# First residual add moved from the feed-forward phase into the attention phase's normalise step, with the group-ordered sum stored in DRAM and four rotating input groups in the second phase

A Trainium2 kernel in raw Bass, reviewed for correctness before it was run.

## The reference

~~~python
import numpy as np
import jax
import jax.numpy as jnp
def _softmax(x, axis=-1):
    return jax.nn.softmax(x, axis=axis)
def _gelu(x):
    return jax.nn.gelu(x, approximate=True)
def _silu(x):
    return jax.nn.silu(x)
def _sigmoid(x):
    return jax.nn.sigmoid(x)
def _layernorm(x, axis=-1, eps=1e-05):
    m = jnp.mean(x, axis=axis, keepdims=True)
    v = jnp.var(x, axis=axis, keepdims=True)
    return (x - m) / jnp.sqrt(v + eps)
def _scatter_add(tgt, idx, src, axis=0):
    return tgt.at[idx].add(src)
def _segment_sum(src, seg, n):
    return jax.ops.segment_sum(src, seg, n)
kernel_name = 'mk_xattn_ffn_d1_seqx_r2_380688'
def setup_inputs(seed: int=0):
    np.random.seed(seed)
    _w = jnp.asarray
    def _rec_inputs():
        import jax
        import jax.numpy as jnp
        _rk = jax.random.key(seed)
        x = 7.22e-05 + 1 * jax.random.normal(jax.random.fold_in(_rk, 1), (8, 512, 1024), jnp.float32)
        _lenS = 512 - jax.random.randint(jax.random.fold_in(_rk, 7), (8,), 0, max(1, 512 // 4) + 1, jnp.int32)
        _lenS2 = 512 - jax.random.randint(jax.random.fold_in(_rk, 8), (8,), 0, max(1, 512 // 4) + 1, jnp.int32)
        _ctx_512P = jax.random.normal(jax.random.fold_in(_rk, 11), (8, 16, 256), jnp.float32)
        _ctx_512c = jax.random.dirichlet(jax.random.fold_in(_rk, 511), 0.3 * jnp.ones((16,), jnp.float32), (8, 512))
        _ctx_512t = jnp.einsum('bsk,bkd->bsd', _ctx_512c, _ctx_512P)
        _ctx_512t = _ctx_512t * jax.lax.rsqrt(jnp.mean(jnp.square(_ctx_512t)) + 1e-12) * 0.953939
        ctx_512 = -0.000514642 + 1.00011 * (_ctx_512t + 0.3 * jax.random.normal(jax.random.fold_in(_rk, 611), (8, 512, 256), jnp.float32))
        return (x, ctx_512)
    x, ctx_512 = _rec_inputs()
    def _L0_xattn_setup():
        import jax, jax.numpy as jnp
        import numpy as np
        import math
        NUM_Q_HEADS = 32
        NUM_KV_HEADS = 8
        key = jax.random.key(seed)
        k1, k2, k3 = jax.random.split(key, 3)
        B, S, E = (2, 1024, 1024)
        kv_E = NUM_KV_HEADS * (E // NUM_Q_HEADS)
        q = jax.random.normal(k1, (B, S, E), dtype=jnp.float32)
        k = jax.random.normal(k2, (B, S, kv_E), dtype=jnp.float32)
        v = jax.random.normal(k3, (B, S, kv_E), dtype=jnp.float32)
        return {'q': q, 'k': k, 'v': v}
    _L0_xattn_all = _L0_xattn_setup()
    _L0_xattn_in = {k: v for k, v in _L0_xattn_all.items() if k in ()}
    del _L0_xattn_all
    def _L0_ffn_setup():
        import jax, jax.numpy as jnp
        import numpy as np
        B, T, D = (4, 512, 1024)
        N, S, H = (8, 8, 8)
        ETA = 1.0
        key = jax.random.key(seed)
        ks = jax.random.split(key, 9)
        return {'x': jax.random.normal(ks[0], (B, T, D), jnp.float32), 'select_weight': jax.random.normal(ks[1], (N, D, S), jnp.float32) / D, 'select_mean_diff': jax.random.normal(ks[2], (N, D), jnp.float32) / D, 'imp_center': jax.random.normal(ks[3], (N,), jnp.float32), 'imp_slope': jax.random.normal(ks[4], (N,), jnp.float32) * 5.0, 'lora_update': jax.random.normal(ks[5], (N, D, H), jnp.float32) * 0.02, 'lora_degen': jax.random.normal(ks[6], (N, D, H), jnp.float32) * 0.02, 'bias_w': jax.random.normal(ks[7], (N, D), jnp.float32) * 0.02, 'debias_w': jax.random.normal(ks[8], (N, D), jnp.float32) * 0.02}
    _L0_ffn_all = _L0_ffn_setup()
    _L0_ffn_in = {k: v for k, v in _L0_ffn_all.items() if k in ('select_weight', 'select_mean_diff', 'imp_center', 'imp_slope', 'lora_update', 'lora_degen', 'bias_w', 'debias_w')}
    del _L0_ffn_all
    return {'x': x, 'ctx_512': ctx_512, 'L0_ffn_select_weight': _L0_ffn_in['select_weight'], 'L0_ffn_select_mean_diff': _L0_ffn_in['select_mean_diff'], 'L0_ffn_imp_center': _L0_ffn_in['imp_center'], 'L0_ffn_imp_slope': _L0_ffn_in['imp_slope'], 'L0_ffn_lora_update': _L0_ffn_in['lora_update'], 'L0_ffn_lora_degen': _L0_ffn_in['lora_degen'], 'L0_ffn_bias_w': _L0_ffn_in['bias_w'], 'L0_ffn_debias_w': _L0_ffn_in['debias_w']}
def reference(x, ctx_512, L0_ffn_select_weight, L0_ffn_select_mean_diff, L0_ffn_imp_center, L0_ffn_imp_slope, L0_ffn_lora_update, L0_ffn_lora_degen, L0_ffn_bias_w, L0_ffn_debias_w):
    import jax
    import jax.numpy as jnp
    def _L0_xattn_ref(q, k, v):
        import jax, jax.numpy as jnp
        import numpy as np
        import math
        NUM_Q_HEADS = 32
        NUM_KV_HEADS = 8
        B, S, E = q.shape
        H, KV = (NUM_Q_HEADS, NUM_KV_HEADS)
        D = E // H
        G = H // KV
        scale = math.sqrt(D)
        qh = q.reshape(B, S, KV, G, D).transpose(0, 2, 3, 1, 4)
        kh = k.reshape(B, S, KV, D).transpose(0, 2, 1, 3)
        vh = v.reshape(B, S, KV, D).transpose(0, 2, 1, 3)
        scores = jnp.einsum('bkgsd,bktd->bkgst', qh, kh) / scale
        weights = jax.nn.softmax(scores, axis=-1)
        out = jnp.einsum('bkgst,bktd->bkgsd', weights, vh)
        return out.transpose(0, 3, 1, 2, 4).reshape(B, S, E)
    def _L0_ffn_ref(x, select_weight, select_mean_diff, imp_center, imp_slope, lora_update, lora_degen, bias_w, debias_w):
        import jax, jax.numpy as jnp
        import numpy as np
        B, T, D = (4, 512, 1024)
        N, S, H = (8, 8, 8)
        ETA = 1.0
        x_diff = x[:, None, :, :] - select_mean_diff[None, :, None, :]
        x_diff = x_diff / jnp.linalg.norm(x_diff, axis=3, keepdims=True)
        cont = jnp.einsum('nds,bntd->bnts', select_weight, x_diff) ** 2
        score = cont.sum(axis=-1)
        gate = jax.nn.sigmoid(imp_slope[None, :, None] * (score - imp_center[None, :, None]))
        sel_scale = gate.max(axis=1)[..., None]
        sel_idx = gate.argmax(axis=1)
        debias = jnp.take(debias_w, sel_idx, axis=0)
        bias = jnp.take(bias_w, sel_idx, axis=0)
        upd = jnp.take(lora_update, sel_idx, axis=0)
        dgn = jnp.take(lora_degen, sel_idx, axis=0)
        x_debias = x - debias
        mod_x = jnp.einsum('btdh,btd->bth', upd, x_debias)
        degen_up = jnp.einsum('btdh,bth->btd', dgn, mod_x)
        mod_x_bias = ETA * (bias + degen_up)
        return (1.0 - sel_scale) * x + sel_scale * mod_x_bias
    x = x + _L0_xattn_ref(_layernorm(x, axis=-1), ctx_512, ctx_512)
    x = x + _L0_ffn_ref(_layernorm(x, axis=-1), L0_ffn_select_weight, L0_ffn_select_mean_diff, L0_ffn_imp_center, L0_ffn_imp_slope, L0_ffn_lora_update, L0_ffn_lora_degen, L0_ffn_bias_w, L0_ffn_debias_w)
    return x
_drawn_inputs = setup_inputs
def setup_inputs(seed=0):
    import zlib
    import numpy as np
    out = dict(_drawn_inputs(seed))
    spreads = {}
    factors = {'L0_ffn_bias_w': 3.508, 'L0_ffn_debias_w': 64.0}
    for name, (base, spread) in spreads.items():
        noise = np.random.default_rng([zlib.crc32(name.encode()), seed]).standard_normal(out[name].shape)
        drawn = base * np.exp(spread * noise) if base else spread * noise
        out[name] = jnp.asarray(drawn.astype(out[name].dtype))
    for name, factor in factors.items():
        out[name] = (out[name] * factor).astype(out[name].dtype)
    return out
~~~

## The kernel before

This version passed the check below.

Parts that the change does not touch are left out, as marked.

~~~python
import concourse.bass as bass
from concourse import mybir
from contextlib import ExitStack
def xattn_ffn(nc: bass.Bass, x, ctx_in, sel_w, sel_mu, imp_center, imp_slope, lora_up, lora_dn,
              bias_w, debias_w, out):
    f32, f16 = mybir.dt.float32, mybir.dt.float16
    ALU = mybir.AluOpType
    ACT = mybir.ActivationFunctionType
    AX = mybir.AxisListType
    P = 128
    B, S, E = x.shape
    CE = ctx_in.shape[2]
    D = 32
    KV = CE // D
    G = E // D // KV
    ST = S // P
    CB = CE // P
    NX, _, NS = sel_w.shape
    EC = E // P
    UNITS = B * KV
    TILES = B * ST
    EPS = 1e-5
    UP = 16.0
    EXP_SCALE = 1.0 / (UP * UP * D ** 0.5)
    SHIFT_UNIT = 4096.0
    NP3 = 3 * D
    STACK = NP3 + 1
    NE = NX * NS
    WC = 2 * NE + NX
    ONE_ROW = 96
    assert NE + NX <= ONE_ROW and G * D == P and S == 512 and NE + NX <= P
    q_scr = nc.dram_tensor("q_split", [B, 2, KV, P, S], f16, kind="Internal").ap()
    k_scr = nc.dram_tensor("k_split", [B, 2, CB, P, S], f16, kind="Internal").ap()
    o_scr = nc.dram_tensor("attended", [B, S, G, KV, D], f32, kind="Internal").ap()
    def wait(eng, sem, count):
        if not isinstance(count, int) or count > 0:
            eng.wait_ge(sem, count)
    with ExitStack() as keep:
        sem = lambda name: keep.enter_context(nc.semaphore(name))
        ident = keep.enter_context(nc.sbuf_tensor("ident", [P, P], f32))
        ones = keep.enter_context(nc.sbuf_tensor("ones", [P, P], f32))
        power = keep.enter_context(nc.sbuf_tensor("power", [P, 1], f32))
        consts_set, ident_set = sem("consts_set"), sem("ident_set")
        SLOTS = 4
        q_stack = keep.enter_context(nc.sbuf_tensor("q_stack", [STACK, SLOTS, G, S], f16))
        k_stack = keep.enter_context(nc.sbuf_tensor("k_stack", [STACK, SLOTS, S], f16))
        q_high = keep.enter_context(nc.sbuf_tensor("q_high", [P, SLOTS, S], f16))
        k_high = keep.enter_context(nc.sbuf_tensor("k_high", [P, SLOTS, S], f16))
        s_in = [sem(f"s_in{i}") for i in range(SLOTS)]
        m_in = [sem(f"m_in{i}") for i in range(SLOTS)]
        rows_set = sem("rows_set")
        def load_unit(sp, u):
            b, h, slot = u // KV, u % KV, u % SLOTS
            c, rows = h * D // P, slice(h * D % P, h * D % P + D)
            sp.dma_start(q_high[:, slot], q_scr[b, 0, h]).then_inc(m_in[slot], 16)
            for g in range(G):
                sp.dma_start(k_high[g * D:(g + 1) * D, slot], k_scr[b, 0, c, rows]).then_inc(m_in[slot], 16)
            for row, part in enumerate((0, 0, 1)):
                sp.dma_start(q_stack[row * D:(row + 1) * D, slot],
                             q_scr[b, part, h].rearrange("(g d) s -> d g s", d=D)).then_inc(s_in[slot], 16)
            for row, part in enumerate((0, 1, 0)):
                sp.dma_start(k_stack[row * D:(row + 1) * D, slot], k_scr[b, part, c, rows]).then_inc(s_in[slot], 16)
        xa0 = keep.enter_context(nc.sbuf_tensor("xa0", [P, ST, E], f32))
        at0 = keep.enter_context(nc.sbuf_tensor("at0", [P, ST, E], f32))
        GROUPS = 3
        t_in = [sem(f"t_in{i}") for i in range(GROUPS * ST)]
        x_tiles = x.rearrange("b (t p) e -> (b t) p e", p=P)
        a_tiles = o_scr.rearrange("b (t p) g h d -> (b t) p (g h d)", p=P)
        kb = lambda name, shape: keep.enter_context(nc.sbuf_tensor(name, shape, f32))
        sel_sb = kb("sel_sb", [P, NX, EC, NS])
        upd_sb = kb("upd_sb", [P, NX, EC, NS])
        deg_sb = kb("deg_sb", [P, NX, EC, NS])
        deg_cols = kb("deg_cols", [P, EC, NE])
        mu_sb = kb("mu_sb", [P, NX, EC])
        deb_sb = kb("deb_sb", [P, NX, EC])
        w_all = kb("w_all", [P, EC, WC])
        down = kb("down", [P, E])
        mix = kb("mix", [P, ST, P])
        prod_mem = kb("prod_mem", [P, 2 * KV * P])
        prod = prod_mem[:, 0:3 * NX * NS * EC].rearrange("p (k n s c) -> p k n s c", k=3, n=NX, s=NS)
        c_part = kb("c_part", [P, WC + 2 * NX])
        cst = kb("cst", [P, WC + 2 * NX])
        neg_slope = kb("neg_slope", [P, NX])
        rank = kb("rank", [P, NX])
        w_in, zeroed, prep, folded = sem("w_in"), sem("zeroed"), sem("prep"), sem("folded")
        down_turned, down_copied, cst_done = sem("down_turned"), sem("down_copied"), sem("cst_done")
        with ExitStack() as own:
            sb = lambda name, shape, dt: own.enter_context(nc.sbuf_tensor(name, shape, dt))
            BANKS, SUMS = 3, 3
            row_max = sb("row_max", [P, 2, G * ST], f32)
            shift = sb("shift", [G * ST, 2, P], f16)
            v_in = sb("v_in", [P, 2, ST, D], f32)
            probs = sb("probs", [P, 2, ST, G, S], f32)
            sums = sb("sums", [P, SUMS, G, S], f32)
            den_t = sb("den_t", [P, S], f32)
            inv = sb("inv", [P, 2, S // D], f32)
            o_t = sb("o_t", [P, 2, S], f32)
            HALF = KV // 2
            o_all = sb("o_all", [P, 2, S // D, HALF, D], f32)
            xin, xn = xa0[:, 0:2], xa0[:, 2:4]
            cin = sb("cin", [P, 2, CE], f32)
            q_parts = prod_mem[:].bitcast(f16).rearrange("p (l h s) -> p l h s", l=2, h=KV)
            k_parts = sb("k_parts", [P, 2, CB, 2 * P], f16)
            stats = sb("stats", [P, 2, 2, 6], f32)
            mv = sb("mv", [P, 2, 2], f32)
            var_eps = sb("var_eps", [P, 2], f32)
            rstd = sb("rstd", [P, 2], f32)
            neg_mean = sb("neg_mean1", [P, 2], f32)
            s_ps = own.enter_context(nc.psum_tensor("s_ps", [P, G, S], f32))
            st_ps = own.enter_context(nc.psum_tensor("st_ps", [P, BANKS, S], f32))
            o_ps = own.enter_context(nc.psum_tensor("o_ps", [P, S], f32))
            shift_in = [sem("shift_in0"), sem("shift_in1")]
            v_sem = [sem("v_in0"), sem("v_in1")]
            a_out = [sem("a_out0"), sem("a_out1")]
            max_scored, reduced, max_turned = sem("max_scored"), sem("reduced"), sem("max_turned")
            shift_made, scored, exped, pv_done = sem("shift_made"), sem("scored"), sem("exped"), sem("pv_done")
            front_done, back_done, den_done = sem("front_done"), sem("back_done"), sem("den_done")
            x_in = [sem("x_in0"), sem("x_in1")]
            stats_done, mv_done, var_ready = sem("stats_done"), sem("mv_done"), sem("var_ready")
            rstd_done, xn_done = sem("rstd_done"), sem("xn_done")
            centred = sem("centred")
            turned, high_done, low_done = sem("turned"), sem("high_done"), sem("low_done")
            split_out = sem("split_out")
            o_taken, den_taken, inv_made, o_made = sem("o_taken"), sem("den_taken"), sem("inv_made"), sem("o_made")
            block = own.enter_context(nc.Block())
            NSC = ST * G
            AHEAD = 2
            live = lambda u: 0 <= u < UNITS
            FIRST, PIECES = ST + 1, 3
            tile_of = lambda u: (u + AHEAD) // 2 + FIRST
            whole = lambda n: FIRST <= n < TILES
            filled = [("part", n, i) for n in range(FIRST) for i in range(PIECES)]
            for u in range(-AHEAD, UNITS + 2):
# ... lines 134 to 143 left out
            KEPT = {"score": 2, "max": 2, "den": 3, "part": 6}
# ... lines 145 to 154 left out
            def _(pool):
# ... lines 156 to 177 left out
                for n in range(NX):
                    pool.memset(rank[:, n:n + 1], float(NX - n)).then_inc(zeroed, 1)
                pool.wait_ge(zeroed, 3 + NX)
                pool.memset(down[ONE_ROW:ONE_ROW + 1, :], 1.0).then_inc(zeroed, 1)
                pool.wait_ge(zeroed, 4 + NX)
                def normalise(u):
                    half, h = u // HALF % 2, u % HALF
                    wait(pool, inv_made, u + 1)
                    wait(pool, o_taken, u + 1)
                    wait(pool, a_out[half], 64 * (u // KV))
                    pool.tensor_tensor(o_all[:, half, :, h, :],
                                       o_t[:, u % 2].rearrange("p (a d) -> p a d", d=D),
                                       inv[:, u % 2].unsqueeze(2).to_broadcast([P, S // D, D]),
                                       ALU.mult).then_inc(o_made, 1)
                for u in range(-AHEAD, UNITS + 2):
                    if live(u - 1):
                        wait(pool, exped, NSC * u)
                        wait(pool, den_done, u - 1)
                        pool.tensor_tensor(sums[:, (2 * u - 1) % SUMS], probs[:, (u - 1) % 2, 2],
                                           probs[:, (u - 1) % 2, 3], ALU.add).then_inc(back_done, 1)
                    if live(u - 2):
                        normalise(u - 2)
                    if u % 2 == 0 and whole(tile_of(u)):
                        inverse_root(tile_of(u))
                    if live(u):
                        wait(pool, exped, NSC * u + NSC // 2)
                        wait(pool, den_done, u - 1)
                        pool.tensor_tensor(sums[:, 2 * u % SUMS], probs[:, u % 2, 0], probs[:, u % 2, 1],
                                           ALU.add).then_inc(front_done, 1)
            @block.sync
            def _(sp):
                def load_x(n):
                    b, t = n // ST, n % ST
                    wait(sp, xn_done, n - 1)
                    wait(sp, turned, PIECES * (n - 2) + 1)
                    sp.dma_start(xin[:, n % 2, :], x[b, t * P:(t + 1) * P, :]).then_inc(x_in[n % 2], 16)
                    sp.dma_start(cin[:, n % 2, :], ctx_in[b, t * P:(t + 1) * P, :]).then_inc(x_in[n % 2], 16)
                def store_split(n):
# ... lines 216 to 225 left out
                def load_v(u):
                    wait(sp, pv_done, ST * (u - 1))
                    sp.dma_start(v_in[:, u % 2], ctx_in[u // KV, :, u % KV * D:(u % KV + 1) * D]
                                 .rearrange("(t p) d -> p t d", p=P)).then_inc(v_sem[u % 2], 16)
                def store_half(u):
                    b, half = u // KV, u // HALF % 2
                    wait(sp, o_made, u + 1)
                    for g in range(G):
                        sp.dma_start(o_scr[b, :, g, half * HALF:(half + 1) * HALF, :]
                                     .rearrange("(a c) h d -> c a (h d)", c=D),
                                     o_all[g * D:(g + 1) * D, half].rearrange("c a h d -> c a (h d)")
                                     ).then_inc(a_out[half], 16)
                for n in range(2):
                    load_x(n)
                for dst, src in ((sel_sb, sel_w), (upd_sb, lora_up), (deg_sb, lora_dn)):
                    sp.dma_start(dst[:].rearrange("p n c s -> p n (c s)"),
                                 src.rearrange("n (p c) s -> p n (c s)", c=EC)).then_inc(w_in, 16)
                sp.dma_start(mu_sb[:], sel_mu.rearrange("n (p c) -> p n c", c=EC)).then_inc(w_in, 16)
                sp.dma_start(deb_sb[:], debias_w.rearrange("n (p c) -> p n c", c=EC)).then_inc(w_in, 16)
                for n in range(ST):
                    load_x(n + 2)
                    if n % 2 == 1:
# ... lines 248 to 255 left out
                for u in range(-AHEAD, UNITS + 3):
                    n = tile_of(u)
                    if u % 2 == 0 and (n - 1) % 2 == 1 and FIRST <= n - 1 < TILES:
                        store_split(n - 1)
                    if live(u + 1):
                        load_v(u + 1)
                        send_shift(u + 1)
                    if live(u - 3) and (u - 3) % HALF == HALF - 1:
                        store_half(u - 3)
                    if SLOTS <= u + 3 < UNITS:
                        wait(sp, scored, NSC * u)
                        if (u + 3) % KV == 0:
                            sp.wait_ge(split_out, 64 * ((u + 3) // KV + 1))
                        load_unit(sp, u + 3)
                    if u % 2 == 0 and n + 1 < TILES:
                        load_x(n + 1)
                    if u == UNITS - 1:
                        for half in range(2):
                            sp.wait_ge(a_out[half], 64)
                        sp.wait_ge(low_done, PIECES * TILES)
                        for t in range(ST):
                            sp.dma_start(xa0[:, t, :], x_tiles[t]).then_inc(t_in[t], 16)
                            sp.dma_start(at0[:, t, :], a_tiles[t]).then_inc(t_in[t], 16)
                sp.wait_ge(w_in, 128)
                for half in range(2):
                    sp.wait_ge(a_out[half], 64 * B)
            @block.tensor
            def _(pe):
                def score_rows(u, t):
                    if t == 0:
                        wait(pe, m_in[u % SLOTS], 16 * (G + 1) * (u // SLOTS + 1))
                    wait(pe, reduced, ST * u + t)
                    for g in range(G):
                        rows = slice(g * D, (g + 1) * D)
                        last = pe.matmul(s_ps[:, g, :], q_high[rows, u % SLOTS, t * P:(t + 1) * P],
                                         k_high[rows, u % SLOTS, :], start=True, stop=True)
                    last.then_inc(max_scored, 1)
                def bank_free(*use):
                    what, u, n = bank_before.get(use, ("nothing", 0, 0))
# ... lines 295 to 302 left out
                def turn_part(n, i):
# ... lines 304 to 309 left out
                    for c in range(CB if i == 0 else KV // 2):
                        src = cin[:, n % 2] if i == 0 else xn[:, n % 2, (i - 1) * E // 2:i * E // 2]
                        last = pe.transpose(bank[:, c * P:(c + 1) * P], src[:, c * P:(c + 1) * P], ident[:])
                    last.then_inc(turned, 1)
                def score_keys(u, t, pair):
                    if t == 0 and pair == 0:
# ... lines 316 to 322 left out
                def gather(u, t):
# ... lines 324 to 327 left out
                    for g in range(G):
                        last = pe.matmul(o_ps[g * D:(g + 1) * D, :], v_in[:, u % 2, t, :],
                                         probs[:, u % 2, t, g, :], start=(t == 0), stop=(t == ST - 1))
                    last.then_inc(pv_done, 1)
                def denominators(u):
                    wait(pe, front_done, u + 1)
# ... lines 334 to 336 left out
                    for part in range(2):
                        for g in range(G):
                            last = pe.matmul(st_ps[g * D:(g + 1) * D, bank_of["den", u, 0], :], ones[:, 0:D],
                                             sums[:, (2 * u + part) % SUMS, g, :], start=(part == 0), stop=(part == 1))
                    last.then_inc(den_done, 1)
                def turn_max(u):
                    wait(pe, reduced, ST * (u + 1))
                    bank_free("max", u, 0)
                    pe.transpose(st_ps[0:G * ST, bank_of["max", u, 0], 0:P], row_max[:, u % 2, :], ident[:]).then_inc(max_turned, 1)
                def ffn_weights():
                    pe.wait_ge(reduced, ST * UNITS)
                    pe.wait_ge(prep, 1)
                    for half in range(2):
                        for i in range(4):
                            last = pe.transpose(s_ps[0:NE, half, i * P:(i + 1) * P],
                                                deg_cols[:, 4 * half + i, :], ident[:])
                        last.then_inc(down_turned, 1)
                    pe.wait_ge(prep, 5)
                    pe.matmul(s_ps[:, 2, 0:WC + 2 * NX], ones[:], c_part[:], start=True, stop=True
# ... lines 356 to 383 left out
            def _(act):
                def ffn_weights():
                    for half in range(2):
                        act.wait_ge(down_turned, half + 1)
                        act.activation(down[0:NE, :].rearrange("m (p c) -> m c p", c=EC)[:, 4 * half:4 * half + 4, :],
                                       s_ps[0:NE, half].rearrange("m (c p) -> m c p", p=P), ACT.Copy
# ... lines 390 to 392 left out
                    act.wait_ge(cst_done, 1)
                    act.activation(neg_slope[:], cst[:, WC + NX:], ACT.Copy, scale=-1.0).then_inc(cst_done, 1)
                def make_shift(u):
                    wait(act, max_turned, u + 1)
                    wait(act, shift_in[u % 2], 16 * (u // 2))
                    act.activation(shift[:, u % 2, :], st_ps[0:G * ST, bank_of["max", u, 0], 0:P], ACT.Copy,
                                   scale=-1.0 / SHIFT_UNIT).then_inc(shift_made, 1)
                def centre(n):
                    wait(act, rstd_done, n + 1)
                    wait(act, turned, PIECES * (n - 1))
                    act.activation(xn[:, n % 2], xin[:, n % 2, :], ACT.Identity, scale=1.0,
                                   bias=neg_mean[:, n % 2:n % 2 + 1]).then_inc(centred, 1)
                def scale_centred(n):
                    act.wait_ge(centred, n + 1)
# ... lines 407 to 427 left out
                for u in range(-AHEAD, UNITS):
                    tile = tile_of(u)
                    for t in range(ST):
                        if u % 2 == 1 and t < PIECES and whole(tile):
                            high_part(tile, t)
                        if live(u):
# ... lines 434 to 436 left out
                            for g in range(G):
                                n = t * G + g
                                wait(act, scored, NSC * u + n + 1)
                                act.activation(probs[:, s, t, g, :], st_ps[:, bank_of["score", u, n], :], ACT.Exp,
                                               scale=EXP_SCALE).then_inc(exped, 1)
                        if t == 0 and live(u + 1):
                            make_shift(u + 1)
# ... lines 444 to 449 left out
            def _(dve):
                def ffn_weights():
# ... lines 452 to 458 left out
                    dve.tensor_scalar(w_all[:, :, 2 * NE:], mu_sb[:].rearrange("p n c -> p c n"), -2.0, None,
                                      ALU.mult).then_inc(prep, 1)
                    for n, (w, m) in enumerate(((sel_sb, mu_sb), (upd_sb, deb_sb))):
                        dve.tensor_tensor(prod[:, n], w[:].rearrange("p n c s -> p n s c"),
                                          m[:].unsqueeze(2).to_broadcast([P, NX, NS, EC]), ALU.mult)
                    dve.scalar_tensor_tensor(out=prod[:, 2, :, 0, :], in0=mu_sb[:], scalar=-1.0, in1=mu_sb[:],
                                             op0=ALU.mult, op1=ALU.mult).then_inc(prep, 1)
                    dve.wait_ge(prep, 2)
                    for n in range(2):
# ... lines 468 to 475 left out
                def take_rows(u):
                    wait(dve, pv_done, ST * (u + 1))
                    wait(dve, o_made, u - 1)
                    dve.transpose(o_t[:, u % 2, :], o_ps[:]).then_inc(o_taken, 1)
                def take_denominators(u):
                    wait(dve, den_done, u + 1)
                    wait(dve, inv_made, u)
                    dve.transpose(den_t[:], st_ps[:, bank_of["den", u, 0], :]).then_inc(den_taken, 1)
                def invert(u):
                    wait(dve, den_taken, u + 1)
                    wait(dve, o_made, u - 1)
                    dve.reciprocal(inv[:, u % 2, :], den_t[:, 0:S:D]).then_inc(inv_made, 1)
                def moments(n):
                    dve.wait_ge(x_in[n % 2], 32 * (n // 2 + 1))
                    dve.bn_stats(stats[:, n % 2, 0, :], xin[:, n % 2, 0:512])
                    dve.bn_stats(stats[:, n % 2, 1, :], xin[:, n % 2, 512:1024]).then_inc(stats_done, 1)
                def variance(n):
                    dve.wait_ge(stats_done, n + 1)
# ... lines 494 to 525 left out
                for u in range(-AHEAD, UNITS + 2):
# ... lines 527 to 530 left out
                    for t in range(ST):
                        if live(u + AHEAD):
                            largest(u + AHEAD, t)
                        if late and t < PIECES:
                            low_part(n, t)
                        if t == 0 and live(u - 1):
                            take_rows(u - 1)
                        if t == 1 and live(u - 2):
                            invert(u - 2)
                        if early and t == 0:
                            moments(n)
                        if early and t == 1:
                            variance(n)
                            guard(n)
                        if t == ST - 1 and live(u - 1):
                            take_denominators(u - 1)
        with ExitStack() as own:
            sb = lambda name, shape, dt: own.enter_context(nc.sbuf_tensor(name, shape, dt))
            xa = [xa0] + [sb(f"xa{i}", [P, ST, E], f32) for i in range(1, GROUPS)]
            at = [at0, sb("at1", [P, ST, E], f32)]
            y = sb("y", [P, 2, E], f32)
            yT = sb("yT", [P, 2, EC, P], f32)
            x_out = sb("x_out", [P, ST, E], f32)
            mixT = sb("mixT", [P, ST, P], f32)
            stats = sb("stats3", [P, 2, 2, 6], f32)
            mv = sb("mv3", [P, GROUPS, ST, 2], f32)
            var_eps = sb("var_eps3", [P, 2], f32)
            neg_mean = sb("neg_mean", [P, 2], f32)
            rstd = sb("rstd3", [P, GROUPS, ST], f32)
            neg_mr = sb("neg_mr", [P, GROUPS, ST], f32)
            z_sb = sb("z_sb", [P, ST, WC], f32)
            sq = sb("sq", [P, ST, NE], f32)
            rows = sb("rows", [P, 12, ST, NX], f32)
            y_sq = sb("y_sq", [P, 2, ST], f32)
            top = sb("top", [P, 2, ST], f32)
            z_e = sb("z_e", [P, ST, NX], f32)
            x_scale = sb("x_scale", [P, GROUPS, ST], f32)
            skip_part = sb("skip_part", [P, ST], f32)
            y_ps = own.enter_context(nc.psum_tensor("y_ps", [P, 2, EC, P], f32))
            z_ps = own.enter_context(nc.psum_tensor("z_ps", [P, 2, 256], f32))
            mix_ps = own.enter_context(nc.psum_tensor("mix_ps", [P, ST, P], f32))
            r_ps = own.enter_context(nc.psum_tensor("r_ps", [P, E], f32))
            x_summed = sem("x_summed")
            t_out = [sem(f"t_out{i}") for i in range(ST)]
            ln_chain, gate_chain = sem("ln_chain"), sem("gate_chain")
            var_ready, rstd_done, y_done = sem("var_ready3"), sem("rstd_done3"), sem("y_done")
            y_turned, yT_done, z_done = sem("y_turned"), sem("yT_done"), sem("z_done")
            z_read, e_ready, e_done, mix_done = sem("z_read"), sem("e_ready"), sem("e_done"), sem("mix_done")
            mix_turned, mixT_done, r_done, final = sem("mix_turned"), sem("mixT_done"), sem("r_done"), sem("final")
            block = own.enter_context(nc.Block())
            def steps(eng, body):
                for q in range(B + 1):
                    body(q, q % GROUPS, q < B, q > 0)
            o_tiles = out.rearrange("b (t p) e -> (b t) p e", p=P)
            @block.sync
            def _(sp):
                def load(q, k, t):
                    n = ST * q + t
                    wait(sp, x_summed, n - 2 * ST + 1)
                    wait(sp, final, n - GROUPS * ST + 1)
                    sp.dma_start(xa[k][:, t, :], x_tiles[n]).then_inc(t_in[ST * k + t], 16)
                    sp.dma_start(at[q % 2][:, t, :], a_tiles[n]).then_inc(t_in[ST * k + t], 16)
                def store(q, t):
                    n = ST * q + t
                    sp.wait_ge(final, n + 1)
                    sp.dma_start(o_tiles[n],
                                 x_out[:, t, :]).then_inc(t_out[t], 16)
                def body(q, k, more, before):
                    for t in range(ST):
                        if before:
                            store(q - 1, t)
                        if q + 2 < B:
                            load(q + 2, (k + 2) % GROUPS, t)
                for t in range(ST):
                    load(1, 1, t)
                steps(sp, body)
                for t in range(ST):
                    sp.wait_ge(t_out[t], 16 * B)
            @block.gpsimd
            def _(pool):
                def add(q, k, t):
                    wait(pool, t_in[ST * k + t], 32 * (q // GROUPS + 1))
                    pool.tensor_tensor(xa[k][:, t, :].rearrange("p (h g d) -> p h g d", h=KV, g=G),
                                       xa[k][:, t, :].rearrange("p (h g d) -> p h g d", h=KV, g=G),
                                       at[q % 2][:, t, :].rearrange("p (g h d) -> p h g d", h=KV, g=G),
                                       ALU.add).then_inc(x_summed, 1)
                def inverse_root(q, k, t):
                    n = ST * q + t
                    wait(pool, var_ready, n + 1)
                    pool.tensor_tensor(rstd[:, k, t:t + 1], var_eps[:, t % 2:t % 2 + 1], power[:],
                                       ALU.pow).then_inc(rstd_done, 1)
                    wait(pool, rstd_done, 2 * n + 1)
                    pool.tensor_tensor(neg_mr[:, k, t:t + 1], rstd[:, k, t:t + 1],
                                       neg_mean[:, t % 2:t % 2 + 1], ALU.mult).then_inc(rstd_done, 1)
                add(0, 0, 0)
                for n in range(TILES):
                    if n + 1 < TILES:
                        add((n + 1) // ST, (n + 1) // ST % GROUPS, (n + 1) % ST)
                    inverse_root(n // ST, n // ST % GROUPS, n % ST)
            @block.tensor
            def _(pe):
                def turn(q, t):
                    n = ST * q + t
                    wait(pe, y_done, n + 1)
                    wait(pe, yT_done, n - 1)
                    for c in range(EC):
                        last = pe.transpose(y_ps[:, t % 2, c, :], y[:, t % 2, c:E:EC], ident[:])
                    last.then_inc(y_turned, 1)
                def project(q, t):
                    n = ST * q + t
# ... lines 641 to 643 left out
                    for c in range(EC):
                        last = pe.matmul(z_ps[:, t % 2, 0:WC], yT[:, t % 2, c, :], w_all[:, c, :],
                                         start=(c == 0), stop=(c == EC - 1))
                    last.then_inc(z_done, 1)
                def turn_mix(q):
                    wait(pe, mix_done, q + 1)
                    wait(pe, mixT_done, q)
                    for t in range(ST):
                        last = pe.transpose(mix_ps[:, t, :], mix[:, t, :], ident[:])
                    last.then_inc(mix_turned, 1)
                def result(q, t):
                    n = ST * q + t
                    wait(pe, mixT_done, q + 1)
                    wait(pe, final, n)
                    for half in range(2):
                        last = pe.matmul(r_ps[:, half * 512:(half + 1) * 512], mixT[:, t, :],
                                         down[:, half * 512:(half + 1) * 512], start=True, stop=True)
                    last.then_inc(r_done, 1)
                def body(q, k, more, before):
                    following = more and not (isinstance(q, int) and q == B - 1)
# ... lines 664 to 689 left out
                        turn(q + 1, 2)
                        project(q + 1, 1)
                steps(pe, body)
            @block.scalar
            def _(act):
                def normalise(q, k, t):
                    n = ST * q + t
                    wait(act, rstd_done, 2 * n + 2)
                    wait(act, y_turned, n - 1)
                    act.activation(y[:, t % 2, :], xa[k][:, t, :], ACT.Identity, scale=rstd[:, k, t:t + 1],
                                   bias=neg_mr[:, k, t:t + 1]).then_inc(y_done, 1)
                def copy_yT(q, t):
                    n = ST * q + t
                    wait(act, y_turned, n + 1)
                    wait(act, z_done, n - 1)
                    act.activation(yT[:, t % 2], y_ps[:, t % 2], ACT.Copy).then_inc(yT_done, 1)
                def body(q, k, more, before):
                    following = more and not (isinstance(q, int) and q == B - 1)
                    after = (k + 1) % GROUPS
                    if not before:
                        normalise(q, k, 0)
# ... lines 711 to 732 left out
                        normalise(q + 1, after, 3)
                        copy_yT(q + 1, 2)
                steps(act, body)
            @block.vector
            def _(dve):
                LN = 2
                ARGS, GATE = 7, 15
                def moments(q, k, t):
                    n, s = ST * q + t, t % 2
                    wait(dve, x_summed, n + 1)
                    dve.bn_stats(stats[:, s, 0, :], xa[k][:, t, 0:512])
                    dve.bn_stats(stats[:, s, 1, :], xa[k][:, t, 512:1024]).then_inc(ln_chain, 1)
                    dve.wait_ge(ln_chain, LN * n + 1)
                    dve.bn_aggr(mv[:, k, t, :], stats[:, s]).then_inc(ln_chain, 1)
                    dve.wait_ge(ln_chain, LN * n + 2)
                    wait(dve, rstd_done, 2 * n - 2)
                    dve.tensor_scalar(neg_mean[:, s:s + 1], mv[:, k, t, 0:1], -1.0, None, ALU.mult)
                    dve.tensor_scalar_add(var_eps[:, s:s + 1], mv[:, k, t, 1:2], EPS).then_inc(var_ready, 1)
                def read_z(q, pair):
# ... lines 752 to 754 left out
                    dve.tensor_tensor(z_sb[:, 2 * pair:2 * pair + 2, :], z_ps[:, :, 0:WC],
                                      cst[:, 0:WC].unsqueeze(1).to_broadcast([P, 2, WC]), ALU.subtract
                                      ).then_inc(z_read, 1)
                row = lambda j: rows[:, j]
                over = lambda v: v.unsqueeze(1).to_broadcast([P, ST, NX])
                each = lambda v: v.unsqueeze(2).to_broadcast([P, ST, NX])
# ... lines 761 to 784 left out
                def gates(q, k):
# ... lines 786 to 794 left out
                    link(dve.tensor_tensor(row(0), row(11), each(top[:, 1, :]), ALU.is_equal))
                    dve.tensor_tensor(x_scale[:, k, :], skip_part[:], rstd[:, k, :], ALU.mult)
                    wait(dve, mix_turned, q)
                    link(dve.tensor_tensor(mix[:, :, NE:NE + NX], row(0), each(top[:, 0, :]), ALU.mult))
                    dve.tensor_tensor(mix[:, :, ONE_ROW], skip_part[:], neg_mr[:, k, :], ALU.mult)
                    dve.tensor_scalar_add(x_scale[:, k, :], x_scale[:, k, :], 1.0)
                    dve.tensor_tensor(mix[:, :, 0:NE].rearrange("p t (n s) -> p t n s", n=NX),
                                      z_sb[:, :, NE:2 * NE].rearrange("p t (n s) -> p t n s", n=NX),
                                      mix[:, :, NE:NE + NX].unsqueeze(3).to_broadcast([P, ST, NX, NS]),
                                      ALU.mult).then_inc(mix_done, 1)
                    assert count[0] == GATE, count
                def finish(q, k, t):
                    n = ST * q + t
                    wait(dve, r_done, n + 1)
                    wait(dve, t_out[t], 16 * q)
                    dve.scalar_tensor_tensor(out=x_out[:, t, :], in0=xa[k][:, t, :],
                                             scalar=x_scale[:, k, t:t + 1], in1=r_ps[:], op0=ALU.mult,
                                             op1=ALU.add).then_inc(final, 1)
                def body(q, k, more, before):
                    following = more and not (isinstance(q, int) and q == B - 1)
                    after, last = (k + 1) % GROUPS, (k - 1) % GROUPS
                    if not before:
                        for t in range(ST):
                            moments(q, k, t)
                    if following:
                        moments(q + 1, after, 0)
                    if more:
# ... lines 822 to 824 left out
                    if before:
                        finish(q - 1, last, 0)
                    if following:
                        moments(q + 1, after, 2)
# ... lines 829 to 842 left out
_INS = ['x', 'ctx_512', 'L0_ffn_select_weight', 'L0_ffn_select_mean_diff', 'L0_ffn_imp_center',
        'L0_ffn_imp_slope', 'L0_ffn_lora_update', 'L0_ffn_lora_degen', 'L0_ffn_bias_w',
        'L0_ffn_debias_w']
def kernel(**inputs):
# ... lines 847 to 852 left out
    for name in _INS:
        a = _np.ascontiguousarray(inputs[name])
        arrays[f"in_{name}_dram"] = a
        args.append(nc.dram_tensor(f"in_{name}_dram", a.shape, _mybir.dt.from_np(a.dtype), kind="ExternalInput").ap())
    args.append(nc.dram_tensor("out_0_dram", inputs['x'].shape, _mybir.dt.float32, kind="ExternalOutput").ap())
# ... lines 858 to 861 left out
~~~

## The change

The attention phase preloads `o_all` with the matching columns of `x`, and GpSimd adds the scaled attention rows onto them, so the DRAM scratch already holds `x + attended`. The second phase then loads one tensor per tile instead of two and drops its GpSimd `add` stage. The freed SBUF gives four rotating `xa` groups, and two batches are fetched before the attention phase ends. The scratch keeps its (g h d) column order, which `normalise` and `finish` undo through their access patterns.

~~~diff
--- before.py
+++ after.py
@@ -30,9 +30,9 @@
     ONE_ROW = 96
     assert NE + NX <= ONE_ROW and G * D == P and S == 512 and NE + NX <= P
     q_scr = nc.dram_tensor("q_split", [B, 2, KV, P, S], f16, kind="Internal").ap()
     k_scr = nc.dram_tensor("k_split", [B, 2, CB, P, S], f16, kind="Internal").ap()
-    o_scr = nc.dram_tensor("attended", [B, S, G, KV, D], f32, kind="Internal").ap()
+    o_scr = nc.dram_tensor("x_attended", [B, S, G, KV, D], f32, kind="Internal").ap()
     def wait(eng, sem, count):
         if not isinstance(count, int) or count > 0:
             eng.wait_ge(sem, count)
     with ExitStack() as keep:
@@ -59,13 +59,11 @@
                 sp.dma_start(q_stack[row * D:(row + 1) * D, slot],
                              q_scr[b, part, h].rearrange("(g d) s -> d g s", d=D)).then_inc(s_in[slot], 16)
             for row, part in enumerate((0, 1, 0)):
                 sp.dma_start(k_stack[row * D:(row + 1) * D, slot], k_scr[b, part, c, rows]).then_inc(s_in[slot], 16)
-        xa0 = keep.enter_context(nc.sbuf_tensor("xa0", [P, ST, E], f32))
-        at0 = keep.enter_context(nc.sbuf_tensor("at0", [P, ST, E], f32))
-        GROUPS = 3
+        GROUPS, EARLY = 4, 2
+        xa_early = [keep.enter_context(nc.sbuf_tensor(f"xa{i}", [P, ST, E], f32)) for i in range(EARLY)]
         t_in = [sem(f"t_in{i}") for i in range(GROUPS * ST)]
-        x_tiles = x.rearrange("b (t p) e -> (b t) p e", p=P)
         a_tiles = o_scr.rearrange("b (t p) g h d -> (b t) p (g h d)", p=P)
         kb = lambda name, shape: keep.enter_context(nc.sbuf_tensor(name, shape, f32))
         sel_sb = kb("sel_sb", [P, NX, EC, NS])
         upd_sb = kb("upd_sb", [P, NX, EC, NS])
@@ -96,9 +94,9 @@
             inv = sb("inv", [P, 2, S // D], f32)
             o_t = sb("o_t", [P, 2, S], f32)
             HALF = KV // 2
             o_all = sb("o_all", [P, 2, S // D, HALF, D], f32)
-            xin, xn = xa0[:, 0:2], xa0[:, 2:4]
+            xin, xn = xa_early[EARLY - 1][:, 0:2], xa_early[EARLY - 1][:, 2:4]
             cin = sb("cin", [P, 2, CE], f32)
             q_parts = prod_mem[:].bitcast(f16).rearrange("p (l h s) -> p l h s", l=2, h=KV)
             k_parts = sb("k_parts", [P, 2, CB, 2 * P], f16)
             stats = sb("stats", [P, 2, 2, 6], f32)
@@ -111,8 +109,9 @@
             o_ps = own.enter_context(nc.psum_tensor("o_ps", [P, S], f32))
             shift_in = [sem("shift_in0"), sem("shift_in1")]
             v_sem = [sem("v_in0"), sem("v_in1")]
             a_out = [sem("a_out0"), sem("a_out1")]
+            xo_in, o_scaled = [sem("xo_in0"), sem("xo_in1")], sem("o_scaled")
             max_scored, reduced, max_turned = sem("max_scored"), sem("reduced"), sem("max_turned")
             shift_made, scored, exped, pv_done = sem("shift_made"), sem("scored"), sem("exped"), sem("pv_done")
             front_done, back_done, den_done = sem("front_done"), sem("back_done"), sem("den_done")
             x_in = [sem("x_in0"), sem("x_in1")]
@@ -183,13 +182,16 @@
                 def normalise(u):
                     half, h = u // HALF % 2, u % HALF
                     wait(pool, inv_made, u + 1)
                     wait(pool, o_taken, u + 1)
-                    wait(pool, a_out[half], 64 * (u // KV))
-                    pool.tensor_tensor(o_all[:, half, :, h, :],
-                                       o_t[:, u % 2].rearrange("p (a d) -> p a d", d=D),
+                    turned_rows = o_t[:, u % 2].rearrange("p (a d) -> p a d", d=D)
+                    pool.tensor_tensor(turned_rows, turned_rows,
                                        inv[:, u % 2].unsqueeze(2).to_broadcast([P, S // D, D]),
-                                       ALU.mult).then_inc(o_made, 1)
+                                       ALU.mult).then_inc(o_scaled, 1)
+                    wait(pool, xo_in[half], 16 * G * HALF * (u // KV + 1))
+                    wait(pool, o_scaled, u + 1)
+                    pool.tensor_tensor(o_all[:, half, :, h, :], o_all[:, half, :, h, :], turned_rows,
+                                       ALU.add).then_inc(o_made, 1)
                 for u in range(-AHEAD, UNITS + 2):
                     if live(u - 1):
                         wait(pool, exped, NSC * u)
                         wait(pool, den_done, u - 1)
@@ -234,8 +236,15 @@
                         sp.dma_start(o_scr[b, :, g, half * HALF:(half + 1) * HALF, :]
                                      .rearrange("(a c) h d -> c a (h d)", c=D),
                                      o_all[g * D:(g + 1) * D, half].rearrange("c a h d -> c a (h d)")
                                      ).then_inc(a_out[half], 16)
+                def load_addend(j, g):
+                    b, half = j // 2, j % 2
+                    wait(sp, a_out[half], 64 * b)
+                    for h in range(HALF):
+                        cols = slice(((half * HALF + h) * G + g) * D, ((half * HALF + h) * G + g + 1) * D)
+                        sp.dma_start(o_all[g * D:(g + 1) * D, half, :, h, :],
+                                     x[b, :, cols].rearrange("(a c) d -> c a d", c=D)).then_inc(xo_in[half], 16)
                 for n in range(2):
                     load_x(n)
                 for dst, src in ((sel_sb, sel_w), (upd_sb, lora_up), (deg_sb, lora_dn)):
                     sp.dma_start(dst[:].rearrange("p n c s -> p n (c s)"),
@@ -261,22 +270,25 @@
                         load_v(u + 1)
                         send_shift(u + 1)
                     if live(u - 3) and (u - 3) % HALF == HALF - 1:
                         store_half(u - 3)
+                    if live(u + 1):
+                        for g in ((2,), (3,), (), (0, 1))[u % HALF]:
+                            load_addend((u + 1) // HALF, g)
                     if SLOTS <= u + 3 < UNITS:
                         wait(sp, scored, NSC * u)
                         if (u + 3) % KV == 0:
                             sp.wait_ge(split_out, 64 * ((u + 3) // KV + 1))
                         load_unit(sp, u + 3)
                     if u % 2 == 0 and n + 1 < TILES:
                         load_x(n + 1)
-                    if u == UNITS - 1:
+                    if u == UNITS - KV:
                         for half in range(2):
-                            sp.wait_ge(a_out[half], 64)
+                            sp.wait_ge(a_out[half], 64 * EARLY)
                         sp.wait_ge(low_done, PIECES * TILES)
-                        for t in range(ST):
-                            sp.dma_start(xa0[:, t, :], x_tiles[t]).then_inc(t_in[t], 16)
-                            sp.dma_start(at0[:, t, :], a_tiles[t]).then_inc(t_in[t], 16)
+                    if UNITS - KV <= u < UNITS:
+                        n = u - (UNITS - KV)
+                        sp.dma_start(xa_early[n // ST][:, n % ST, :], a_tiles[n]).then_inc(t_in[n], 16)
                 sp.wait_ge(w_in, 128)
                 for half in range(2):
                     sp.wait_ge(a_out[half], 64 * B)
             @block.tensor
@@ -545,10 +557,9 @@
                         if t == ST - 1 and live(u - 1):
                             take_denominators(u - 1)
         with ExitStack() as own:
             sb = lambda name, shape, dt: own.enter_context(nc.sbuf_tensor(name, shape, dt))
-            xa = [xa0] + [sb(f"xa{i}", [P, ST, E], f32) for i in range(1, GROUPS)]
-            at = [at0, sb("at1", [P, ST, E], f32)]
+            xa = xa_early + [sb(f"xa{i}", [P, ST, E], f32) for i in range(EARLY, GROUPS)]
             y = sb("y", [P, 2, E], f32)
             yT = sb("yT", [P, 2, EC, P], f32)
             x_out = sb("x_out", [P, ST, E], f32)
             mixT = sb("mixT", [P, ST, P], f32)
@@ -569,9 +580,8 @@
             y_ps = own.enter_context(nc.psum_tensor("y_ps", [P, 2, EC, P], f32))
             z_ps = own.enter_context(nc.psum_tensor("z_ps", [P, 2, 256], f32))
             mix_ps = own.enter_context(nc.psum_tensor("mix_ps", [P, ST, P], f32))
             r_ps = own.enter_context(nc.psum_tensor("r_ps", [P, E], f32))
-            x_summed = sem("x_summed")
             t_out = [sem(f"t_out{i}") for i in range(ST)]
             ln_chain, gate_chain = sem("ln_chain"), sem("gate_chain")
             var_ready, rstd_done, y_done = sem("var_ready3"), sem("rstd_done3"), sem("y_done")
             y_turned, yT_done, z_done = sem("y_turned"), sem("yT_done"), sem("z_done")
@@ -585,12 +595,10 @@
             @block.sync
             def _(sp):
                 def load(q, k, t):
                     n = ST * q + t
-                    wait(sp, x_summed, n - 2 * ST + 1)
                     wait(sp, final, n - GROUPS * ST + 1)
-                    sp.dma_start(xa[k][:, t, :], x_tiles[n]).then_inc(t_in[ST * k + t], 16)
-                    sp.dma_start(at[q % 2][:, t, :], a_tiles[n]).then_inc(t_in[ST * k + t], 16)
+                    sp.dma_start(xa[k][:, t, :], a_tiles[n]).then_inc(t_in[ST * k + t], 16)
                 def store(q, t):
                     n = ST * q + t
                     sp.wait_ge(final, n + 1)
                     sp.dma_start(o_tiles[n],
@@ -598,35 +606,26 @@
                 def body(q, k, more, before):
                     for t in range(ST):
                         if before:
                             store(q - 1, t)
-                        if q + 2 < B:
-                            load(q + 2, (k + 2) % GROUPS, t)
+                        if EARLY < q + GROUPS - 1 < B:
+                            load(q + GROUPS - 1, (k + GROUPS - 1) % GROUPS, t)
                 for t in range(ST):
-                    load(1, 1, t)
+                    load(EARLY, EARLY, t)
                 steps(sp, body)
                 for t in range(ST):
                     sp.wait_ge(t_out[t], 16 * B)
             @block.gpsimd
             def _(pool):
-                def add(q, k, t):
-                    wait(pool, t_in[ST * k + t], 32 * (q // GROUPS + 1))
-                    pool.tensor_tensor(xa[k][:, t, :].rearrange("p (h g d) -> p h g d", h=KV, g=G),
-                                       xa[k][:, t, :].rearrange("p (h g d) -> p h g d", h=KV, g=G),
-                                       at[q % 2][:, t, :].rearrange("p (g h d) -> p h g d", h=KV, g=G),
-                                       ALU.add).then_inc(x_summed, 1)
                 def inverse_root(q, k, t):
                     n = ST * q + t
                     wait(pool, var_ready, n + 1)
                     pool.tensor_tensor(rstd[:, k, t:t + 1], var_eps[:, t % 2:t % 2 + 1], power[:],
                                        ALU.pow).then_inc(rstd_done, 1)
                     wait(pool, rstd_done, 2 * n + 1)
                     pool.tensor_tensor(neg_mr[:, k, t:t + 1], rstd[:, k, t:t + 1],
                                        neg_mean[:, t % 2:t % 2 + 1], ALU.mult).then_inc(rstd_done, 1)
-                add(0, 0, 0)
                 for n in range(TILES):
-                    if n + 1 < TILES:
-                        add((n + 1) // ST, (n + 1) // ST % GROUPS, (n + 1) % ST)
                     inverse_root(n // ST, n // ST % GROUPS, n % ST)
             @block.tensor
             def _(pe):
                 def turn(q, t):
@@ -695,10 +694,11 @@
                 def normalise(q, k, t):
                     n = ST * q + t
                     wait(act, rstd_done, 2 * n + 2)
                     wait(act, y_turned, n - 1)
-                    act.activation(y[:, t % 2, :], xa[k][:, t, :], ACT.Identity, scale=rstd[:, k, t:t + 1],
-                                   bias=neg_mr[:, k, t:t + 1]).then_inc(y_done, 1)
+                    act.activation(y[:, t % 2, :].rearrange("p (h g d) -> p h g d", h=KV, g=G),
+                                   xa[k][:, t, :].rearrange("p (g h d) -> p h g d", h=KV, g=G),
+                                   ACT.Identity, scale=rstd[:, k, t:t + 1], bias=neg_mr[:, k, t:t + 1]).then_inc(y_done, 1)
                 def copy_yT(q, t):
                     n = ST * q + t
                     wait(act, y_turned, n + 1)
                     wait(act, z_done, n - 1)
@@ -738,9 +738,9 @@
                 LN = 2
                 ARGS, GATE = 7, 15
                 def moments(q, k, t):
                     n, s = ST * q + t, t % 2
-                    wait(dve, x_summed, n + 1)
+                    wait(dve, t_in[ST * k + t], 16 * (q // GROUPS + 1))
                     dve.bn_stats(stats[:, s, 0, :], xa[k][:, t, 0:512])
                     dve.bn_stats(stats[:, s, 1, :], xa[k][:, t, 512:1024]).then_inc(ln_chain, 1)
                     dve.wait_ge(ln_chain, LN * n + 1)
                     dve.bn_aggr(mv[:, k, t, :], stats[:, s]).then_inc(ln_chain, 1)
@@ -806,11 +806,16 @@
                 def finish(q, k, t):
                     n = ST * q + t
                     wait(dve, r_done, n + 1)
                     wait(dve, t_out[t], 16 * q)
-                    dve.scalar_tensor_tensor(out=x_out[:, t, :], in0=xa[k][:, t, :],
-                                             scalar=x_scale[:, k, t:t + 1], in1=r_ps[:], op0=ALU.mult,
-                                             op1=ALU.add).then_inc(final, 1)
+                    by_head = lambda v, g: v.rearrange("p (h g d) -> p g h d", h=KV, g=G)[:, g]
+                    for g in range(G):
+                        last = dve.scalar_tensor_tensor(out=by_head(x_out[:, t, :], g),
+                                                        in0=xa[k][:, t, g * KV * D:(g + 1) * KV * D]
+                                                        .rearrange("p (h d) -> p h d", d=D),
+                                                        scalar=x_scale[:, k, t:t + 1], in1=by_head(r_ps[:], g),
+                                                        op0=ALU.mult, op1=ALU.add)
+                    last.then_inc(final, 1)
                 def body(q, k, more, before):
                     following = more and not (isinstance(q, int) and q == B - 1)
                     after, last = (k + 1) % GROUPS, (k - 1) % GROUPS
                     if not before:
~~~

## The check

The check is the build for the chip, then a run in the instruction-level simulator with its race detector on. The run must end, and the outputs must be finite and agree with the reference within bounds. The ways it can end:

A. it passes
B. a data race: two accesses to the same memory (SBUF, PSUM or DRAM) that nothing orders, a PSUM bank conflict among them
C. a semaphore race: a wait that different increments can meet, or an increment or clear that is not ordered with a wait and can change what the wait sees
D. deadlock or hang: instructions wait on each other for ever, whether the build finds the cycle, the simulator stops, or the run times out
E. NaN or inf turns up in an output or on the way
F. wrong values: finite, but they differ from the reference by more than the check allows
G. a read of memory that was never written or still holds another tile's data, or an access out of bounds
H. the build refuses the kernel: no space, an operand or instruction that the hardware rules do not allow, or a check of the builder such as low-precision accumulation
I. the chip stops the program with an error

## The review, before the run

**`o_all`, the riskiest buffer.** It now has DMA writers, a GpSimd read-modify-write and DMA readers.
- `load_addend(j, g)` issues at u=4j-1 (g 0,1), 4j (g 2) and 4j+1 (g 3). At u=-1, Python gives `-1 % 4 == 3`, so j=0 gets its first loads. The last group, j=15, is loaded at u=59, 60 and 61.
- Each call makes 4 DMAs of 16, so a half receives 4·4·16 = 256 per batch. That equals `16 * G * HALF * (u // KV + 1)`.
- Reuse is closed by `wait(sp, a_out[half], 64 * b)`. The previous store of that half is issued at u=4j-2, one trip before the wait.
- Stores of batch b depend on loads of batch b, so no later increment can help meet either count. `xo_in` ends at 2048, fully waited on by GpSimd.

**Deadlock.** `normalise(4j)` runs at GpSimd trip 4j+2 and needs SP to reach trip 4j+1.
- Before that point SP needs `pv_done` for unit 4j, the shift for unit 4j+2, and `o_made` for unit 4j-5.
- The first DVE step that needs `normalise(4j)` is `take_rows(4j+2)`, at DVE trip 4j+3. No cycle closes.

**`o_t` and `inv`.** The product is now in place, then `wait(pool, o_scaled, u + 1)`, then the add. DVE rewrites either slot only after `wait(dve, o_made, u - 1)`, and `o_made` fires on the add, after the last read.

**Layout.** Source column `((half*HALF+h)*G+g)*D` is x's (kv, g, d) order. Row s=a·32+c goes to partition g·32+c, index a, which matches `store_half`.

**Early loads.**
- At u=56 SP waits for `a_out[half]` ≥ 128, which covers batches 0 and 1 in both halves. Earlier `load_addend` waits have already required at least 384.
- `xa_early[1]` aliases `xin` and `xn`. `low_done` ≥ 96 means every tile has been through moments, centring, transpose and split.
- Tile 31 enters at u=50 and its `store_split` is issued at u=52, so moving this wait from u=63 to u=56 is safe.
- `xa_early[0]` is otherwise untouched. Reassigning `n` at the end of the trip is harmless, because the next trip sets it again.

**Second-phase groups.**
- Batches 0 and 1 are preloaded and batch 2 is loaded before `steps`. Then q=0..4 load batches 3..7 into k=3,0,1,2,3.
- Each `t_in[ST*k+t]` gets 16 per use, matching `16 * (q // GROUPS + 1)`.
- Overwriting `xa[k]` waits for `final` of the tile four batches back. DVE's `finish` and, transitively, ACT's `normalise` precede that.
- `rstd`, `neg_mr`, `x_scale` and `mv` are sized by `GROUPS`, so their reuse distance grows.

**Dropped `x_summed`.** DVE waits on the load itself. ACT's read follows through `var_ready` and `rstd_done`.

**`finish`.** Four DVE instructions write disjoint (h, d) slices and only the last increments `final`. The two `bn_stats` calls already rely on the same in-order completion. `r_ps` is reused after `wait(pe, final, n)`, and `x_out` after `t_out`. There is still one PSUM tensor input, and the two free dimensions match an existing `scalar_tensor_tensor`.

**Shapes and rules.** ACT's new pattern has three free dimensions, [8, 4, 32], on both sides; three are already used in `tensor_tensor`. Mean and variance ignore column order. `y` is written back in (h g d) order, so `w_all` and `down` are unchanged.

**Space.** Phase one keeps two 16 KiB tiles, as before. Phase two has four such tiles in place of five. Phase one needs about 69 semaphores in the code shown, against the 256 on the core that the Trainium skill's overview page gives, of which some are reserved.

**Numerics.** The product rounds, then the sum rounds, both in fp32 as before. Every byte of `o_all` and `xa` is loaded before it is read.

The place that deserves the least trust is the `o_all` hand-off between `load_addend`, `normalise` and `store_half`. Its counts and order close in the code shown. A small doubt remains over the PE schedule that is left out and over the larger semaphore value.

A 87%, B 4%, C 2%, D 3%, E 0.5%, F 1.5%, G 0.5%, H 1%, I 0.5%

Forecast: A

## The result

The version passed the check. It also gave the right result on a Trainium2 chip.

## An earlier try

An earlier version of this change was refused by the build:

~~~text
AssertionError: scalar_tensor_tensor: in0 lowers to [[4096, 128], [32, 8], [256, 4], [1, 32]], which has 3 free dimensions of more than one element; the compiler back end takes at most two besides the partition dimension (contiguous dimensions merge: slice or rearrange the operand so that they do, or issue one scalar_tensor_tensor per outer index) (the compiler back end: "ScalarTensorTensor instruction requires 2D or 3D inputs")
  line 844, in _: steps(dve, body)
  line 593, in steps: body(q, q % GROUPS, q < B, q > 0)
  line 828, in body: finish(q - 1, last, 0)
  line 811, in finish: dve.scalar_tensor_tensor(out=natural(x_out[:, t, :]),
~~~

From that version to this one:

~~~diff
--- before.py
+++ after.py
@@ -801,23 +801,26 @@
                     dve.tensor_tensor(mix[:, :, 0:NE].rearrange("p t (n s) -> p t n s", n=NX),
                                       z_sb[:, :, NE:2 * NE].rearrange("p t (n s) -> p t n s", n=NX),
                                       mix[:, :, NE:NE + NX].unsqueeze(3).to_broadcast([P, ST, NX, NS]),
                                       ALU.mult).then_inc(mix_done, 1)
                     assert count[0] == GATE, count
                 def finish(q, k, t):
                     n = ST * q + t
                     wait(dve, r_done, n + 1)
                     wait(dve, t_out[t], 16 * q)
-                    natural = lambda v: v.rearrange("p (h g d) -> p h g d", h=KV, g=G)
-                    dve.scalar_tensor_tensor(out=natural(x_out[:, t, :]),
-                                             in0=xa[k][:, t, :].rearrange("p (g h d) -> p h g d", h=KV, g=G),
-                                             scalar=x_scale[:, k, t:t + 1], in1=natural(r_ps[:]), op0=ALU.mult,
-                                             op1=ALU.add).then_inc(final, 1)
+                    by_head = lambda v, g: v.rearrange("p (h g d) -> p g h d", h=KV, g=G)[:, g]
+                    for g in range(G):
+                        last = dve.scalar_tensor_tensor(out=by_head(x_out[:, t, :], g),
+                                                        in0=xa[k][:, t, g * KV * D:(g + 1) * KV * D]
+                                                        .rearrange("p (h d) -> p h d", d=D),
+                                                        scalar=x_scale[:, k, t:t + 1], in1=by_head(r_ps[:], g),
+                                                        op0=ALU.mult, op1=ALU.add)
+                    last.then_inc(final, 1)
                 def body(q, k, more, before):
                     following = more and not (isinstance(q, int) and q == B - 1)
                     after, last = (k + 1) % GROUPS, (k - 1) % GROUPS
                     if not before:
                         for t in range(ST):
                             moments(q, k, t)
                     if following:
                         moments(q + 1, after, 0)
                     if more:
~~~

## Why

The riskiest hand-off is `o_all`, which now has DMA writers, a GpSimd read-modify-write and DMA readers.

**Loads before the add.** `load_addend` issues HALF = 4 DMAs for each of G = 4 groups, 16 increments each, so 256 per half and batch. `wait(pool, xo_in[half], 16 * G * HALF * (u // KV + 1))` asks for exactly that. The next batch's loads into that half first pass `wait(sp, a_out[half], 64 * b)`, whose stores wait on `o_made`, which follows this wait. So no later increment can help meet the count. A count without `HALF` would be 64, and the first add could read bytes not yet loaded (not run).

**Stores before the next loads.** The same `a_out` wait keeps new columns of `x` from landing while `store_half` still reads. Group j's first loads are at SP trip 4j-1, and the last store of the same half is at trip 4j-2. If that call stood at trip 4j-3, the waiter would come before the store in SP's own code, and SP would wait on a DMA it had not issued (not run).

**The moved `o_made`.** It now sits on the add. Both `take_rows` (`wait(dve, o_made, u - 1)`) and `store_half` rely on it. Left on the multiply, it would let VectorE rewrite `o_t` and the store read `o_all` before the add was done (not run). The in-place product is ordered before the add by `wait(pool, o_scaled, u + 1)`.

**Progress.** `normalise(4j)` at GpSimd trip 4j+2 needs SP's load at trip 4j+1. Before it, SP needs `pv_done` for unit 4j and `o_made` only through unit 4j-5. VectorE first needs `o_made` of unit 4j in `take_rows(4j+2)`, at its trip 4j+3. The chain runs forward. The wait inside `send_shift` is left out of the listing, and the run ended.

**Early loads.** `xin` and `xn` alias `xa_early[1]`, first overwritten from `a_tiles` at u = 60. The wait `sp.wait_ge(low_done, PIECES * TILES)` stands at u = 56. The `64 * EARLY` wait covers both fetched batches. SP has by then already waited for 384 or more on each half, so the old value of 64 would have been harmless.

**Second phase.** Each `t_in` takes one 16 per use, and `moments` waits `16 * (q // GROUPS + 1)`. Keeping 32 would have hung it: the second 16 of a group comes only from a load that waits on `final`, which needs `moments` first (not run). Trip q loads batch q+3 into group (q-1) % 4: for q from 1 to 4 that is the group whose batch was just finished, and at q = 0 it is group 3, which no batch has used yet.

**Column order.** Scratch and `xa` are in (g h d) order. `normalise` on ScalarE writes `y` back in (h g d), so `w_all` and `down` are unchanged. `finish` pairs `xa[k][:, t, g * KV * D:(g + 1) * KV * D]` with `by_head(..., g)` of `x_out` and `r_ps`, and the same d, h and g meet.

**The operand limit.** The earlier try wrote `finish` as one instruction, and the build refused it: in0 had "3 free dimensions of more than one element". The split per g leaves 8 by 32 for `x_out` and `r_ps`, and a contiguous 256 for in0. This is the one place where a different form was tried. The ScalarE `activation` keeps three free dimensions on its input and builds, so the limit belongs to the instruction.

Not settled: which of the waits are indispensable, since none was removed in a run, and the parts of the PE and SP schedule that are left out.

## On a chip

The version also gave the right result on a Trainium2 chip, so little is left open here. In general the Trainium skill's page "VectorE: DVE Perf Modes" reports stale same-engine reads on the chip when no semaphore stands between two Vector instructions. By the code, none of the four instructions in `finish` reads another's output.

## The review in hindsight

The forecast was right. The step that decided it was the `o_all` accounting: 256 increments against `16 * G * HALF * (u // KV + 1)`, the store at trip 4j-2 before the load at trip 4j-1, and "Stores of batch b depend on loads of batch b, so no later increment can help meet either count." The deadlock trace also named the right pair of trips.

One step is weak. "ACT's new pattern has three free dimensions, [8, 4, 32], on both sides; three are already used in `tensor_tensor`" takes one instruction's allowance as proof for another on a different engine. The refused try and the version that built together show that the limit differs by instruction: three free dimensions build in `activation` and `tensor_tensor` and fail in `scalar_tensor_tensor`. The same reasoning would have let the refused `finish` through. For `finish` itself the review compared with an existing `scalar_tensor_tensor`, which is the sound comparison, though it did not say why the split into four was needed.

## What to carry to other kernels

When a layout change is pushed into access patterns, count the free dimensions left after merging for each operand of each instruction, and compare only with uses of that same instruction: here `scalar_tensor_tensor` takes two where `activation` and `tensor_tensor` take three. When a buffer turns from write-only into preload, update and store, check both directions of reuse with real counts, and check that the completion increment sits on the last instruction that touches the buffer. When two loads per tile become one, follow the change into every wait on that semaphore.
